# A change to a kernel

A Trainium2 kernel in raw Bass. Each change is traced through the code before it is run; then its result is given, and at the end why.

## The inputs

The reference program's inputs, by name, type and shape:

~~~text
x: float32 [32, 128, 512]
ctx_512: float32 [32, 128, 128]
g_xattn: float32 [1]
g_ffn: float32 [1]
L0_ffn_Wr: float32 [512, 7]
L0_ffn_br: float32 [7]
L0_ffn_gate_bias: float32 [7]
L0_ffn_Wup: float32 [7, 512, 512]
L0_ffn_bup: float32 [7, 512]
L0_ffn_Wgate: float32 [7, 512, 512]
L0_ffn_bgate: float32 [7, 512]
L0_ffn_Wdown: float32 [7, 512, 512]
L0_ffn_bdown: float32 [7, 512]
L0_ffn_Wsu: float32 [512, 512]
L0_ffn_bsu: float32 [512]
L0_ffn_Wsg: float32 [512, 512]
L0_ffn_bsg: float32 [512]
L0_ffn_Wsd: float32 [512, 512]
L0_ffn_bsd: float32 [512]
~~~

## The kernel

This version passes the check below. Parts that the changes do not touch are left out, as marked.

~~~python
import concourse.bass as bass
from concourse import mybir
from contextlib import ExitStack
import numpy as np
F32 = mybir.dt.float32
F16 = mybir.dt.float16
I32 = mybir.dt.int32
ALU = mybir.AluOpType
ACT = mybir.ActivationFunctionType
AX = mybir.AxisListType
P = 128
NB = 32
HID = 512
KT = HID // P
# ... lines 15 to 21 left out
E_R = 7
E_ALL = 8
TT = 256
# ... lines 25 to 27 left out
SLOT_TILES = NB * P * 2 // TT + E_R - 1
SH_TILES = NB * P // TT
SH_A = SH_TILES // 2
# ... lines 31 to 37 stand in the diff
        return
    eng.wait_ge(sem, value)
def program(nc, a, out):
    ctx = ExitStack()
    phase = ExitStack()
    with ctx:
        def sb(name, shape, dt, where=ctx):
            return where.enter_context(nc.sbuf_tensor(name, shape, dt))
        def sem(name):
            return ctx.enter_context(nc.semaphore(name))
# ... lines 48 to 54 stand in the diff
        tri = sb("tri", [P, P], F16)
        one16 = sb("one16", [P, P], F16)
        gts = sb("gts", [P, 2], F32)
        tg = sb("tg", [P, 2], F32)
        st1 = sb("st1", [P, NB, 6], F32)
        mv1 = sb("mv1", [P, NB, 2], F32)
        ln = sb("ln", [P, 6, NB], F32)
        ln2 = sb("ln2", [P, 6, NB], F32)
        st2 = sb("st2", [P, NB, 6], F32)
        mv2 = sb("mv2", [P, NB, 2], F32)
        eps = sb("eps", [P, 1], F32)
        wr32 = sb("wr32", [P, KT, E_R], F32)
# ... lines 67 to 76 stand in the diff
        xn32 = sa("xn32", [P, 2, HID], F32)
        qcat = sa("qcat", [P, 2, NH, 4, D], F16)
        kcat = sa("kcat", [P, 2, NKV, 2, 4, D], F16)
        qT = sa("qT", [P, 2, BLK, P], F16)
        kT = sa("kT", [P, 2, NKV, P], F16)
        negm = sa("negm", [P, 2, UNITS, HPU], F16)
# ... lines 83 to 96 left out
        msum = sa("msum", [P, NB, 8], F16)
        mx = sa("mx", [P, NB], F32)
        rev8 = sa("rev8", [P, 8], F32)
        sel = sa("sel", [P, 2, NB], F32)
        ex = sa("ex", [P, 2, NB], F32)
        e8 = sa("e8", [P, 6, 8], F32)
# ... lines 103 to 111 stand in the diff
        bd = sb("bd", [P, 2, HID], F32)
        xs = sb("xs", [P, 2, 2, 2 * HID], F16)
        xT = sb("xT", [P, 2, 2, KT, TT], F16)
        u32 = sb("u32", [P, 2, KT, TT], F32)
        uhl = sb("uhl", [P, 2, KT, TT], F16)
        sl = sb("sl", [P, KT, TT], F32)
        g32 = sb("g32", [P, KT, TT], F32)
# ... lines 119 to 126 stand in the diff
                  "xn_ready kh_ready qh_ready k_split v_ready q_split tk_done tq0_done tq1_done kT_ready qT0_ready qT1_ready "
                  "plo_g plo_v m_done max_done t_done exp_done pv_done att_ready x1_ready rec_done st2_ready "
                  "w64_ready whi_ready wlo_ready "
# ... lines 130 to 136 stand in the diff
        w_out = [sem(f"w_out{j}") for j in range(2)]
        x2_out = [sem(f"x2_out{j}") for j in range(2)]
# ... lines 139 to 148 stand in the diff
        Ob = PS[3]
        Rb16 = [Rb[:, j, :].bitcast(F16).rearrange("p (n c) -> p n c", c=P) for j in range(2)]
        Obv = [Ob[:, j, 0:(NH // 2) * (D + 1)].rearrange("p (h c) -> p h c", c=D + 1) for j in range(2)]
        LG = PS[0][:, 0, 0:NB * 8].rearrange("p (b e) -> p b e", e=8)
        def over_batches(eng, body):
            body(0, 0, True, False)
            body(0, 1, False, False)
            body(1, 0, False, False)
            with eng.Fori(1, NB // 2 - 1) as i:
# ... lines 158 to 163 stand in the diff
            n = NB // XC
            for c in range(XC):
                sp.dma_start(X[:, c * n:(c + 1) * n, :], xv[:, c * n:(c + 1) * n, :]).then_inc(x_in[c], 16)
                if c == 0:
                    sp.dma_start(C[:, :, :], a["ctx"].rearrange("b t d -> t b d")).then_inc(S["ctx_in"], 16)
                    sp.dma_start(gts[:, 0:1], a["g_xattn"].unsqueeze(0).to_broadcast([P, 1])).then_inc(S["const_in"], 16)
                    sp.dma_start(gts[:, 1:2], a["g_ffn"].unsqueeze(0).to_broadcast([P, 1])).then_inc(S["const_in"], 16)
                    sp.dma_start(brb[:, :], a["br"].unsqueeze(0).to_broadcast([P, E_R])).then_inc(S["const_in"], 16)
                    sp.dma_start(gbb[:, :], a["gbias"].unsqueeze(0).to_broadcast([P, E_R])).then_inc(S["const_in"], 16)
                    sp.dma_start(wr32[:, :, :], a["wr"].rearrange("(k p) e -> p k e", p=P)).then_inc(S["wr_in"], 16)
            def load_w(b, par):
                sp.dma_start(wst[:, par, :, :], a["wall"][b]).then_inc(w_in[par], 16)
            def store_w(half, par, last):
                b = 2 * half + par
                sp.wait_ge(S["wlo_ready"], b + 1)
# ... lines 179 to 185 left out
            with sp.Fori(0, NB // KT - 1) as e:
                for j in range(KT):
                    sp.wait_ge(S["wlo_ready"], KT * e + j + 1)
# ... lines 189 to 193 left out
            def store_x2(i):
                for par in range(2):
                    b = 2 * i + par
                    sp.wait_ge(S["x2l_ready"], b + 1)
                    sp.wait_ge(S["x2h_ready"], b + 1)
                    sp.dma_start(xnd[bass.ds(b * P, P), :], xhl[:, par, :, :].rearrange("p h c -> p (h c)")).then_inc(x2_out[par], 16)
            with sp.Fori(0, NB // 2) as i:
                store_x2(i)
            sp.wait_ge(S["phaseC"], 1)
            for par in range(2):
# ... lines 204 to 276 stand in the diff
            def link(ins):
                cp[0] += 1
                ins.then_inc(S["chainp"], 1)
                g.wait_ge(S["chainp"], cp[0])
# ... lines 281 to 283 left out
            g.affine_select(out=id32[:, :], in_=id32[:, :], compare_op=ALU.not_equal, fill=1.0, base=0,
                            pattern=[[-1, P]], channel_multiplier=1).then_inc(S["id_ready"], 1)
            g.wait_ge(S["id_ready"], 2)
            g.tensor_copy(id16[:, :], id32[:, :]).then_inc(S["id_ready"], 1)
            g.affine_select(out=tri[:, :], in_=one16[:, :], compare_op=ALU.is_gt, fill=0.0, base=0,
                            pattern=[[1, P]], channel_multiplier=-1).then_inc(S["id_ready"], 1)
# ... lines 290 to 292 left out
            g.wait_ge(S["vone"], 4)
            for par in range(2):
                g.memset(kcat[:, par, :, :, 3, 0:1], 1.0).then_inc(S["vone"], 1)
# ... lines 296 to 304 stand in the diff
            g.dma_start(idd.rearrange("(c p) o -> c (p o)", p=P), idr[:, :]).then_inc(S["idz"], 16)
            def split_kq(half, par):
                b = 2 * half + par
                g.wait_ge(S["kh_ready"], b + 1)
                cv = C[:, bass.ds(b, 1), :].rearrange("p o (h d) -> p (o h) d", d=D)
                g.tensor_tensor(kcat[:, par, :, :, 1, :], cv.unsqueeze(2).to_broadcast([P, NKV, 2, D]),
                                kcat[:, par, :, :, 0, :], ALU.subtract).then_inc(S["k_split"], 1)
                g.wait_ge(S["qh_ready"], b + 1)
                g.wait_ge(S["xn_ready"], b + 1)
                g.tensor_tensor(qcat[:, par, :, 0, :], xn32[:, par, :].rearrange("p (h d) -> p h d", d=D),
                                qcat[:, par, :, 1, :], ALU.subtract).then_inc(S["q_split"], 1)
            def low_p(half, par, u):
                g.wait_ge(S["exp_done"], 2 * (UNITS * (2 * half + par) + u + 1))
                g.tensor_tensor(Ps[:, u % 2, 1, :, :], Pt[:, u % 2, :, :], Ps[:, u % 2, 0, :, :], ALU.subtract).then_inc(S["plo_g"], 1)
            def residual(half, par):
                b = 2 * half + par
                g.wait_ge(S["att_ready"], 2 * b + 2)
                xv = X[:, bass.ds(b, 1), :].rearrange("p o c -> p (o c)")
                g.tensor_tensor(xv, xv, att[:, par, :], ALU.add).then_inc(S["x1_ready"], 1)
            def weights_lo(half, par):
                b = 2 * half + par
                g.wait_ge(S["whi_ready"], b + 1)
                g.tensor_tensor(whl[:, par, :, 1, :], wst[:, par, :, :], whl[:, par, :, 0, :], ALU.subtract).then_inc(S["wlo_ready"], 1)
# ... lines 328 to 340 left out
            def low2(i, first):
                for par in range(2):
# ... lines 343 to 345 left out
                    g.tensor_tensor(xhl[:, par, 1, :], xn32[:, par, :], xhl[:, par, 0, :], ALU.subtract).then_inc(S["x2l_ready"], 1)
            low2(0, True)
            with g.Fori(1, NB // 2) as i:
                low2(i, False)
# ... lines 350 to 408 stand in the diff
            act.activation(tg[:, :], gts[:, :], ACT.Tanh).then_inc(S["tanh_done"], 1)
            act.wait_ge(S["id_ready"], 1)
            act.wait_ge(S["var1"], 1)
# ... lines 412 to 416 left out
            def high(half, par):
# ... lines 418 to 424 left out
                act.activation(qcat[:, par, :, 1:3, :], X[:, bass.ds(b, 1), :].rearrange("p o (h d) -> p (o h) d", d=D).unsqueeze(2).to_broadcast([P, NH, 2, D]),
                               ACT.Identity, bias=ln[:, 1, bass.ds(b, 1)], scale=ln[:, 0, bass.ds(b, 1)]).then_inc(S["qh_ready"], 1)
# ... lines 427 to 461 left out
            def norm2(i, first):
                for par in range(2):
# ... lines 464 to 467 left out
                    act.activation(xhl[:, par, 0, :], X[:, bass.ds(b, 1), :].rearrange("p o c -> p (o c)"),
                                   ACT.Identity, bias=ln2[:, 1, bass.ds(b, 1)], scale=ln2[:, 0, bass.ds(b, 1)]).then_inc(S["x2h_ready"], 1)
# ... lines 470 to 473 left out
            act.activation(ex[:, :, :], sel[:, :, :], ACT.Exp).then_inc(S["rt_exp"], 1)
            act.wait_ge(S["phaseC"], 1)
            def evac_x(i, par):
                act.wait_ge(S["xt_done"], 2 * i + 1)
# ... lines 478 to 488 stand in the diff
                                             bias=bb[:, par, 0, m:m + 1], scale=1.0 / WS)
                    ins.then_inc(S["u_ready"], 2 // 2)
            def gate_out(i, par):
                for hf in range(2):
                    act.wait_ge(S["l2_done"], 2 * i + hf + 1)
                    need(act, S["g_ready"], 2 * i - 1 + hf)
                    for m in range(2 * hf, 2 * hf + 2):
# ... lines 496 to 519 stand in the diff
            def link(ins):
                cv[0] += 1
                ins.then_inc(S["chain"], 1)
                v.wait_ge(S["chain"], cv[0])
            n = NB // XC
            v.wait_ge(S["wr_in"], 16)
            v.tensor_scalar(wr32[:, :, :], wr32[:, :, :], WS, None, ALU.mult).then_inc(S["wrs_ready"], 1)
# ... lines 527 to 547 left out
            v.tensor_tensor(wrs[:, 1, :, :], wr32[:, :, :], wrs[:, 0, :, :], ALU.subtract).then_inc(S["wrs_ready"], 1)
            def norm1(half, par):
                b = 2 * half + par
                need(v, S["q_split"], b - 1)
                v.tensor_scalar(xn32[:, par, :], X[:, bass.ds(b, 1), :].rearrange("p o c -> p (o c)"), ln[:, 0, bass.ds(b, 1)],
                                ln[:, 1, bass.ds(b, 1)], ALU.mult, ALU.add).then_inc(S["xn_ready"], 1)
# ... lines 554 to 561 left out
            def maxes(half, par, u):
                k = 2 * (UNITS * (2 * half + par) + u)
                for odd in range(2):
                    v.wait_ge(S["m_done"], k + odd + 1)
                    v.tensor_reduce(negm[:, par, u, odd * 4:odd * 4 + 4], Mb[:, odd, :].rearrange("p (j t) -> p j t", t=CTX),
                                    AX.X, ALU.max, negate=True).then_inc(S["max_done"], 1)
            def low_p(half, par, u):
                v.wait_ge(S["exp_done"], 2 * (UNITS * (2 * half + par) + u + 1))
                v.tensor_tensor(Ps[:, u % 2, 1, :, :], Pt[:, u % 2, :, :], Ps[:, u % 2, 0, :, :], ALU.subtract).then_inc(S["plo_v"], 1)
            def normalise(half, par, hf):
                b = 2 * half + par
                v.wait_ge(S["pv_done"], UNITS * b + 2 * hf + 2)
                v.reciprocal(rec[:, hf, :], Obv[hf][:, :, D]).then_inc(S["rec_done"], 1)
                v.wait_ge(S["rec_done"], 4 * b + 2 * hf + 1)
                v.tensor_scalar(rec[:, hf, :], rec[:, hf, :], tg[:, 0:1], None, ALU.mult).then_inc(S["rec_done"], 1)
                v.wait_ge(S["rec_done"], 4 * b + 2 * hf + 2)
                need(v, S["x1_ready"], b - 1)
                v.tensor_tensor(att[:, par, hf * 256:(hf + 1) * 256].rearrange("p (h d) -> p h d", d=D), Obv[hf][:, :, 0:D],
                                rec[:, hf, :].unsqueeze(2).to_broadcast([P, NH // 2, D]), ALU.mult).then_inc(S["att_ready"], 1)
# ... lines 581 to 625 left out
            def norm2(i, first):
                for par in range(2):
# ... lines 628 to 630 left out
                    v.tensor_scalar(xn32[:, par, :], X[:, bass.ds(b, 1), :].rearrange("p o c -> p (o c)"), ln2[:, 0, bass.ds(b, 1)],
                                    ln2[:, 1, bass.ds(b, 1)], ALU.mult, ALU.add).then_inc(S["x2n_ready"], 1)
# ... lines 633 to 662 left out
            v.tensor_tensor(msum[:, :, :], oh[:, 0, :, :], oh[:, 1, :, :], ALU.add).then_inc(S["rt_mask"], 1)
            link(v.tensor_tensor(mx[:, :], sel[:, 0, :], sel[:, 1, :], ALU.max))
            v.tensor_tensor(sel[:, :, :], sel[:, :, :], mx[:, :].unsqueeze(1).to_broadcast([P, 2, NB]), ALU.subtract).then_inc(S["rt_sel"], 1)
# ... lines 666 to 689 left out
            link(v.tensor_scalar(e8[:, 5, :], e8[:, 5, :], float(TT), None, ALU.mult))
            tot = dst
            link(v.tensor_tensor(tot[:, :, :], src[:, :, :], r1[:, :, :], ALU.subtract))
            link(v.tensor_tensor(tot[:, :, :], tot[:, :, :], over_b(e8[:, 5, :]), ALU.add))
            link(v.tensor_tensor(tot[:, :, :], tot[:, :, :], RNK, ALU.add))
# ... lines 695 to 712 stand in the diff
                need(v, S["l1_done"], 2 * i - 2)
                v.tensor_copy(xT[:, par, :, :, P:TT], PS[3][:, 1, :].bitcast(F16).rearrange("p (h k c) -> p h k c", h=2, k=KT)).then_inc(S["xTv_ready"], 1)
            def split_u(i, par):
                for hf in range(2):
                    ms = slice(2 * hf, 2 * hf + 2)
                    v.wait_ge(S["u_ready"], 2 * i + hf + 1)
                    need(v, S["l2_done"], 2 * i)
                    v.tensor_copy(uhl[:, 0, ms, :], u32[:, par, ms, :]).then_inc(S["uh_ready"], 1)
                    v.wait_ge(S["uh_ready"], 2 * i + hf + 1)
                    v.tensor_tensor(uhl[:, 1, ms, :], u32[:, par, ms, :], uhl[:, 0, ms, :], ALU.subtract).then_inc(S["ul_ready"], 1)
            def gating(i, par):
# ... lines 724 to 777 stand in the diff
            pe.wait_ge(S["vone"], 6)
            def tr_k(half, par):
                b = 2 * half + par
                pe.wait_ge(S["k_split"], b + 1)
                need(pe, S["qT1_ready"], b)
# ... lines 783 to 890 left out
            with pe.Fori(1, NB // 2) as i:
                gates(i, False)
            pe.wait_ge(S["rt_mask"], 1)
            pe.wait_ge(S["exp_done"], 2 * UNITS * NB)
# ... lines 895 to 905 stand in the diff
                    for n in range(2 * KT):
# ... lines 907 to 914 stand in the diff
                        for n, (w, x, k) in enumerate(TERMS):
# ... lines 916 to 930 stand in the diff
                    for n, (w, x, k) in enumerate(TERMS):
# ... lines 932 to 954 stand in the diff
    from concourse import mybir as _mybir
    from concourse.bass_utils import run_bass_kernel_spmd as _run
    def joined(routed, shared):
        return np.concatenate([np.asarray(routed), np.asarray(shared)[None]], axis=0)
# ... lines 959 to 961 left out
    bcol = cols.reshape(E_ALL, 2 * KT, P).transpose(0, 2, 1)
# ... lines 963 to 976 left out
~~~

## The check

Each version is built for the chip and then run in the instruction-level simulator with its race detector on. The run must end, and the outputs must be finite and agree with the reference within bounds. A version can fail by a data race, a semaphore race, a deadlock, NaN or inf, wrong values, a read of memory that it has not written, or a refusal by the build. The simulator fills memory that was never written with NaN and refuses most reads of bytes that still belong to an earlier tile.

## Change 1, to the kernel above

~~~diff
--- before.py
+++ after.py
@@ -31,7 +31,8 @@
 N_TILES = SLOT_TILES + SH_TILES
 SH_B0 = SH_A + SLOT_TILES
 R_COLS = SLOT_TILES * TT // P
-COLS = N_TILES * TT // P
+EARLY = NB * SH_A // SH_TILES
+SB = 4
 XC = 8
 def need(eng, sem, value):
     if isinstance(value, int) and value <= 0:
@@ -48,7 +49,7 @@
         wsc = nc.dram_tensor("wsc", (E_ALL, 3, P, KT * 2 * HID), F16, kind="Internal").ap()
         xnd = nc.dram_tensor("xnd", (NB * P, 2 * HID), F16, kind="Internal").ap()
         idd = nc.dram_tensor("idd", (R_COLS * P, 1), F32, kind="Internal").ap()
-        ysl = nc.dram_tensor("ysl", (COLS * P, HID), F32, kind="Internal").ap()
+        ysl = nc.dram_tensor("ysl", (SH_B0 * TT, HID), F32, kind="Internal").ap()
         X = sb("X", [P, NB, HID], F32)
         id16 = sb("id16", [P, P], F16)
         id32 = sb("id32", [P, P], F32)
@@ -67,10 +68,16 @@
         wrs = sb("wrs", [P, 2, KT, E_R], F16)
         brb = sb("brb", [P, E_R], F32)
         gbb = sb("gbb", [P, E_R], F32)
-        idx = sb("idx", [P, COLS], I32)
-        pos = sb("pos", [P, 2, NB], I32)
+        idx = sb("idx", [P, R_COLS], I32)
+        pos = sb("pos", [P, NB, 2], I32)
         prb = sb("prb", [P, 2, NB], F32)
         etab = sb("etab", [P, N_TILES], I32)
+        chg = sb("chg", [P, N_TILES], I32)
+        tok = sb("tok", [P, NB], F32)
+        idr = sb("idr", [R_COLS, P], F32)
+        rpos = sb("rpos", [P, NB, 2], I32)
+        sct = sb("sct", [P, 2, SB, 2], I32)
+        stk = sb("stk", [P, 2, SB], F32)
         def sa(name, shape, dt):
             return sb(name, shape, dt, phase)
         C = sa("C", [P, NB, NKV * D], F32)
@@ -103,9 +110,6 @@
         i8 = sa("i8", [P, 2, 8], I32)
         it = sa("it", [P, SLOT_TILES], F32)
         ef = sa("ef", [P, 2, SLOT_TILES], F32)
-        tok = sa("tok", [P, NB], F32)
-        idr = sa("idr", [R_COLS, P], F32)
-        ex_i = sa("ex_i", [P, 2, NB], I32)
         phase.close()
         wb = sb("wb", [P, 2, 3, KT, 2, HID], F16)
         bb = sb("bb", [P, 2, 2, KT], F32)
@@ -119,8 +123,9 @@
         ghl = sb("ghl", [P, 2, KT, TT], F16)
         ixr = sb("ixr", [P, 2, 2], I32)
         yb = sb("yb", [P, 2, 2, HID], F32)
-        yg = sb("yg", [P, 2, 3, HID], F32)
-        ob = sb("ob", [P, 2, HID], F32)
+        yg = sb("yg", [P, 4, 2, HID], F32)
+        ys = sb("ys", [P, 2, HID], F32)
+        ob = sb("ob", [P, 4, HID], F32)
         PS = [ctx.enter_context(nc.psum_tensor(f"PS{i}", [P, 2, 512], F32)) for i in range(4)]
         S = {}
         for n in ("ctx_in const_in wr_in id0 id_ready ones_ready vone tanh_done tg_free var1 std1 ln1_ready chain chainp "
@@ -130,7 +135,7 @@
                   "var2 std2 ln2_ready x2n_ready x2h_ready x2l_ready t2_done x2T_ready gate_done wrs_ready wrh_ready "
                   "rt_mask rt_cnt rt_sel rt_exp rt_pos rt_etab idz id_scat id_load idT idx_ready phaseC "
                   "xt_done xTa_ready xTv_ready l1_done l2_done l3_done u_ready uh_ready ul_ready s_ready g_ready gh_ready gl_ready y_ready "
-                  "ix_ready cmb_done").split():
+                  "ix_ready sct_ready cx").split():
             S[n] = sem(n)
         x_in = [sem(f"x_in{c}") for c in range(XC)]
         w_in = [sem(f"w_in{j}") for j in range(2)]
@@ -139,10 +144,13 @@
         wl_in = [[sem(f"wl_in{l}{j}") for j in range(2)] for l in range(3)]
         bi_in = [sem(f"bi_in{j}") for j in range(2)]
         xs_in = [sem(f"xs_in{j}") for j in range(2)]
+        xg_in = [sem(f"xg_in{j}") for j in range(2)]
         y_out = [sem(f"y_out{j}") for j in range(2)]
-        yg_in = [sem(f"yg_in{j}") for j in range(2)]
-        ysh_in = [sem(f"ysh_in{j}") for j in range(2)]
-        o_out = [sem(f"o_out{j}") for j in range(2)]
+        scat = [sem(f"scat{j}") for j in range(2)]
+        yg_in = [sem(f"yg_in{j}") for j in range(4)]
+        ys_in = [sem(f"ys_in{j}") for j in range(2)]
+        cmb = [sem(f"cmb{j}") for j in range(4)]
+        o_out = [sem(f"o_out{j}") for j in range(4)]
         block = ctx.enter_context(nc.Block())
         Mb, Tb = PS[0], PS[1]
         Rb = PS[2]
@@ -158,6 +166,28 @@
                 body(i, 1, False, False)
                 body(i + 1, 0, False, False)
             body(NB // 2 - 1, 1, False, True)
+        def loads(half):
+            if isinstance(half, int):
+                return min(max(1, half - SH_A // 2 + 2), SLOT_TILES // 2 + 2)
+            return half - SH_A // 2 + 2
+        def tokens(half, shared=None):
+            if shared is None:
+                shared = not SH_A // 2 <= half < SH_B0 // 2
+            if not shared:
+                return xg_in, 32 * (half - SH_A // 2 + 1)
+            late = isinstance(half, int) and half < SH_A // 2 or shared == "early"
+            return xs_in, 32 * (half + 1 if late else half - SLOT_TILES // 2 + 1)
+        def over_tiles(tile):
+            first, second = SH_A // 2, SH_B0 // 2
+            peeled = [0], [first - 1], [second - 1, second], [N_TILES // 2 - 1]
+            loops = [(lambda h: 1, lambda h: tokens(h, "early")), (loads, lambda h: tokens(h, False)),
+                     (lambda h: loads(N_TILES), lambda h: tokens(h, "late"))]
+            for n, halves in enumerate(peeled):
+                for half in halves:
+                    for par in range(2):
+                        tile(half, par, loads, tokens)
+                if n < 3:
+                    yield halves[-1] + 1, peeled[n + 1][0], *loops[n]
         @block.sync
         def _(sp):
             xv = a["x"].rearrange("b p d -> p b d")
@@ -204,73 +234,87 @@
                 sp.wait_ge(w_out[par], 16 * (NB // 2))
             def expert(i):
                 return sp.value_load(etab[0:1, bass.ds(i, 1)], min_val=0, max_val=E_ALL - 1)
-            def load_layer(l, e, par):
+            def other(i):
+                return {"cond": sp.value_load(chg[0:1, bass.ds(i, 1)], min_val=0, max_val=1)}
+            def load_layer(l, e, par, cond):
                 sp.dma_start(wb[:, par, l, :, :, :].rearrange("p k h c -> p (k h c)"),
-                             wsc[bass.ds(e, 1), l].rearrange("o p r -> (o p) r")).then_inc(wl_in[l][par], 16)
-            def load_bias(e, par):
+                             wsc[bass.ds(e, 1), l].rearrange("o p r -> (o p) r"), **cond).then_inc(wl_in[l][par], 16)
+            def load_bias(e, par, cond):
                 sp.dma_start(bb[:, par, :, :].rearrange("p l k -> p (l k)"),
-                             a["bcol"][bass.ds(e, 1)].rearrange("o p r -> (o p) r")).then_inc(bi_in[par], 16)
-                sp.dma_start(bd[:, par, :], a["bdown"][bass.ds(e, 1), :].to_broadcast([P, HID])).then_inc(bi_in[par], 16)
+                             a["bcol"][bass.ds(e, 1)].rearrange("o p r -> (o p) r"), **cond).then_inc(bi_in[par], 16)
+                sp.dma_start(bd[:, par, :], a["bdown"][bass.ds(e, 1), :].to_broadcast([P, HID]), **cond).then_inc(bi_in[par], 16)
             def store_y(i, par):
                 sp.wait_ge(S["y_ready"], 2 * i + 2)
                 sp.dma_start(ysl[bass.ds(i * TT, TT), :].rearrange("(t p) c -> p t c", p=P), yb[:, par, :, :]).then_inc(y_out[par], 16)
+            def load_x(i, par, b):
+                need(sp, S["xt_done"], 2 * i - 2)
+                for t in range(2):
+                    sp.dma_start(xs[:, par, t, :], xnd[bass.ds((b + t) * P, P), :]).then_inc(xs_in[par], 16)
+            always = {}
             for i in range(2):
-                e = expert(i)
-                load_bias(e, i)
+                load_x(i, i, 2 * i)
                 for l in range(3):
-                    load_layer(l, e, i)
-            e = expert(2)
-            sp.wait_ge(S["l1_done"], 2)
-            load_layer(0, e, 0)
-            def tile(i, par, more2, more3):
-                if more2:
-                    e2 = expert(i + 2)
-                if more3:
+                    load_layer(l, E_R, i, always)
+                    if l == 0:
+                        load_bias(E_R, i, always)
+            with sp.Fori(0, SH_A // 2 - 1) as h:
+                for par in range(2):
+                    load_x(2 * h + par + 2, par, 4 * h + 2 * par + 4)
+                    store_y(2 * h + par, par)
+            def turn(i, par, cond2, cond3, xb=None):
+                e2 = expert(i + 2)
+                k2 = cond2(i + 2)
+                if cond3 is not None:
                     e3 = expert(i + 3)
-                if more2:
-                    sp.wait_ge(S["l2_done"], 2 * i + 2)
-                    load_layer(1, e2, par)
-                if more3:
+                    k3 = cond3(i + 3)
+                sp.wait_ge(S["l2_done"], 2 * i + 2)
+                load_layer(1, e2, par, k2)
+                if xb is not None:
+                    load_x(i + 2, par, xb)
+                if cond3 is not None:
                     sp.wait_ge(S["l1_done"], 2 * i + 4)
-                    load_layer(0, e3, 1 - par)
-                if more2:
-                    sp.wait_ge(S["l3_done"], 2 * i + 2)
-                    load_layer(2, e2, par)
+                    load_layer(0, e3, 1 - par, k3)
+                sp.wait_ge(S["l3_done"], 2 * i + 2)
+                load_layer(2, e2, par, k2)
                 store_y(i, par)
-                if more2:
-                    load_bias(e2, par)
-            with sp.Fori(0, N_TILES // 2 - 2) as h:
-                tile(2 * h, 0, True, True)
-                tile(2 * h + 1, 1, True, True)
-            for i in range(N_TILES - 4, N_TILES):
-                tile(i, i % 2, i + 2 < N_TILES, i + 3 < N_TILES)
-            for par in range(2):
-                sp.wait_ge(y_out[par], 16 * (N_TILES // 2))
-            def load_sh(b, base, par):
-                sp.dma_start(yg[:, par, 2, :], ysl[bass.ds(base + b * P, P), :]).then_inc(ysh_in[par], 16)
-            def put(b, par):
-                sp.wait_ge(S["cmb_done"], b + 1)
-                sp.dma_start(out[b].rearrange("p c -> p c") if isinstance(b, int) else out[bass.ds(b, 1)].rearrange("o p c -> (o p) c"),
-                             ob[:, par, :]).then_inc(o_out[par], 16)
-            load_sh(0, 0, 0)
-            load_sh(1, 0, 1)
-            half = NB // 2
-            with sp.Fori(0, half // 2 - 1) as h:
-                for par in range(2):
-                    put(2 * h + par, par)
-                    load_sh(2 * h + par + 2, 0, par)
-            off = SH_B0 * TT - half * P
-            for par in range(2):
-                put(half - 2 + par, par)
-                load_sh(half + par, off, par)
-            with sp.Fori(half // 2, half - 1) as h:
-                for par in range(2):
-                    put(2 * h + par, par)
-                    load_sh(2 * h + par + 2, off, par)
-            for par in range(2):
-                put(NB - 2 + par, par)
-            for par in range(2):
-                sp.wait_ge(o_out[par], 16 * (NB // 2))
+                load_bias(e2, par, k2)
+            def yes(i):
+                return always
+            e = expert(SH_A)
+            sp.wait_ge(S["l1_done"], 2 * SH_A - 2)
+            load_layer(0, e, 0, always)
+            turn(SH_A - 2, 0, yes, yes)
+            turn(SH_A - 1, 1, yes, other)
+            with sp.Fori(SH_A // 2, SH_B0 // 2 - 1) as h:
+                for par in range(2):
+                    turn(2 * h + par, par, other, other)
+            turn(SH_B0 - 2, 0, other, other, EARLY)
+            turn(SH_B0 - 1, 1, other, None, EARLY + 2)
+            def early_rows(n):
+                for k in range(2):
+                    need(sp, cmb[k], n)
+                    sp.dma_start(ys[:, k, :], ysl[bass.ds((2 * n + k) * P, P), :]).then_inc(ys_in[k], 16)
+            def puts(n):
+                for slot in range(4):
+                    sp.wait_ge(cmb[slot], n + 1)
+                    b = 2 * n + slot % 2 + (EARLY if slot >= 2 else 0)
+                    sp.dma_start(out[bass.ds(b, 1)].rearrange("o p c -> (o p) c"), ob[:, slot, :]).then_inc(o_out[slot], 16)
+            n_late = SH_TILES - SH_A
+            load_x(SH_B0 + 2, 0, EARLY + 4)
+            early_rows(0)
+            def late(j, par, more):
+                if more:
+                    load_x(SH_B0 + j + 2, par, EARLY + 2 * j + 4)
+                puts(j - 1)
+                early_rows(j)
+            with sp.Fori(0, n_late // 2 - 2) as h:
+                late(2 * h + 1, 1, True)
+                late(2 * h + 2, 0, True)
+            for j in range(n_late - 3, n_late):
+                late(j, j % 2, j + 2 < n_late)
+            puts(n_late - 1)
+            for slot in range(4):
+                sp.wait_ge(o_out[slot], 16 * n_late)
         @block.gpsimd
         def _(g):
             cp = [0]
@@ -296,9 +340,6 @@
             g.iota(tok[:, :], pattern=[[P, NB]], base=0, channel_multiplier=1, allow_small_or_imprecise_dtypes=True).then_inc(S["id_ready"], 1)
             g.iota(rev8[:, :], pattern=[[-1, 8]], base=8, channel_multiplier=0, allow_small_or_imprecise_dtypes=True).then_inc(S["id_ready"], 1)
             g.iota(it[:, :], pattern=[[1, SLOT_TILES]], base=0, channel_multiplier=0, allow_small_or_imprecise_dtypes=True).then_inc(S["id_ready"], 1)
-            ca = SH_A * TT // P
-            g.iota(idx[:, 0:ca], pattern=[[P, ca]], base=0, channel_multiplier=1).then_inc(S["idx_ready"], 1)
-            g.iota(idx[:, COLS - ca:COLS], pattern=[[P, ca]], base=ca * P, channel_multiplier=1).then_inc(S["idx_ready"], 1)
             g.memset(etab[:, 0:SH_A], E_R).then_inc(S["idx_ready"], 1)
             g.memset(etab[:, SH_B0:N_TILES], E_R).then_inc(S["idx_ready"], 1)
             link(g.memset(idr[:, :], 0.0))
@@ -350,59 +391,58 @@
             g.wait_ge(S["idz"], 16)
             g.wait_ge(S["rt_pos"], 1)
             g.wait_ge(S["id_ready"], 7)
-            for b in range(NB):
-                for k in range(2):
-                    g.indirect_dma_start(out=idd, out_offset=bass.IndirectOffsetOnAxis(ap=ex_i[:, k, b:b + 1], axis=0),
-                                         in_=tok[:, b:b + 1], in_offset=None).then_inc(S["id_scat"], 16)
+            def scatter(h, first):
+                for j in range(2):
+                    if not first:
+                        g.wait_ge(scat[j], 16 * 2 * SB * h)
+                        g.nop(nofuse=True)
+                    g.tensor_copy(sct[:, j, :, :], rpos[:, bass.ds((2 * h + j) * SB, SB), :]).then_inc(S["sct_ready"], 1)
+                    g.tensor_copy(stk[:, j, :], tok[:, bass.ds((2 * h + j) * SB, SB)]).then_inc(S["sct_ready"], 1)
+                    g.wait_ge(S["sct_ready"], 4 * h + 2 * j + 2)
+                    g.nop(nofuse=True)
+                    for b in range(SB):
+                        for k in range(2):
+                            g.indirect_dma_start(out=idd, out_offset=bass.IndirectOffsetOnAxis(ap=sct[:, j, b, k:k + 1], axis=0),
+                                                 in_=stk[:, j, b:b + 1], in_offset=None).then_inc(scat[j], 16)
+            scatter(0, True)
+            with g.Fori(1, NB // SB // 2) as h:
+                scatter(h, False)
+            for j in range(2):
+                g.wait_ge(scat[j], 16 * NB)
+            g.dma_start(idr[:, :], idd.rearrange("(c p) o -> c (p o)", p=P)).then_inc(S["id_load"], 16)
             for par in range(2):
                 g.wait_ge(x2_out[par], 16 * (NB // 2))
-            g.wait_ge(S["id_scat"], 16 * 2 * NB)
-            g.dma_start(idr[:, :], idd.rearrange("(c p) o -> c (p o)", p=P)).then_inc(S["id_load"], 16)
-            g.wait_ge(S["idx_ready"], 5)
             g.wait_ge(S["phaseC"], 1)
+            g.wait_ge(S["idx_ready"], 3)
             def gather(i, par):
-                need(g, S["xt_done"], 2 * i - 2)
+                g.wait_ge(S["xt_done"], 2 * i - 2)
                 g.nop(nofuse=True)
-                g.tensor_copy(ixr[:, par, :], idx[:, bass.ds(2 * i, 2)]).then_inc(S["ix_ready"], 1)
-                g.wait_ge(S["ix_ready"], i + 1)
+                g.tensor_copy(ixr[:, par, :], idx[:, bass.ds(2 * (i - SH_A), 2)]).then_inc(S["ix_ready"], 1)
+                g.wait_ge(S["ix_ready"], i - SH_A + 1)
                 g.nop(nofuse=True)
                 for t in range(2):
                     g.indirect_dma_start(out=xs[:, par, t, :], out_offset=None, in_=xnd,
-                                         in_offset=bass.IndirectOffsetOnAxis(ap=ixr[:, par, t:t + 1], axis=0)).then_inc(xs_in[par], 16)
-            def g_lo(i):
-                for hf in range(2):
-                    g.wait_ge(S["gh_ready"], 2 * i + hf + 1)
-                    g.tensor_tensor(ghl[:, 1, 2 * hf:2 * hf + 2, :], g32[:, 2 * hf:2 * hf + 2, :],
-                                    ghl[:, 0, 2 * hf:2 * hf + 2, :], ALU.subtract).then_inc(S["gl_ready"], 1)
-            gather(0, 0)
-            gather(1, 1)
-            g_lo(0)
-            gather(2, 0)
-            with g.Fori(0, N_TILES // 2 - 2) as h:
-                g_lo(2 * h + 1)
-                gather(2 * h + 3, 1)
-                g_lo(2 * h + 2)
-                gather(2 * h + 4, 0)
-            g_lo(N_TILES - 3)
-            gather(N_TILES - 1, 1)
-            g_lo(N_TILES - 2)
-            g_lo(N_TILES - 1)
+                                         in_offset=bass.IndirectOffsetOnAxis(ap=ixr[:, par, t:t + 1], axis=0)).then_inc(xg_in[par], 16)
+            with g.Fori(SH_A // 2, SH_B0 // 2) as h:
+                for par in range(2):
+                    gather(2 * h + par, par)
             for par in range(2):
-                g.wait_ge(y_out[par], 16 * (N_TILES // 2))
-            def fetch(b, par):
-                g.nop(nofuse=True)
-                g.tensor_copy(ixr[:, par, :].unsqueeze(2), pos[:, :, bass.ds(b, 1)]).then_inc(S["ix_ready"], 1)
-                g.wait_ge(S["ix_ready"], N_TILES + b + 1)
-                g.nop(nofuse=True)
-                for k in range(2):
-                    g.indirect_dma_start(out=yg[:, par, k, :], out_offset=None, in_=ysl,
-                                         in_offset=bass.IndirectOffsetOnAxis(ap=ixr[:, par, k:k + 1], axis=0)).then_inc(yg_in[par], 16)
-            fetch(0, 0)
-            fetch(1, 1)
-            with g.Fori(1, NB // 2) as h:
-                for par in range(2):
-                    g.wait_ge(S["cmb_done"], 2 * h + par - 1)
-                    fetch(2 * h + par, par)
+                g.wait_ge(y_out[par], 16 * (SH_B0 // 2))
+            def fetch(n):
+                for slot in range(4):
+                    b = 2 * n + slot % 2 + (EARLY if slot >= 2 else 0)
+                    if not isinstance(n, int):
+                        g.wait_ge(cmb[slot], n)
+                        g.nop(nofuse=True)
+                    g.tensor_copy(ixr[:, slot % 2, :].unsqueeze(1), pos[:, bass.ds(b, 1), :]).then_inc(S["ix_ready"], 1)
+                    g.wait_ge(S["ix_ready"], SLOT_TILES + 4 * n + slot + 1)
+                    g.nop(nofuse=True)
+                    for k in range(2):
+                        g.indirect_dma_start(out=yg[:, slot, k, :], out_offset=None, in_=ysl,
+                                             in_offset=bass.IndirectOffsetOnAxis(ap=ixr[:, slot % 2, k:k + 1], axis=0)).then_inc(yg_in[slot], 16)
+            fetch(0)
+            with g.Fori(1, SH_TILES - SH_A) as n:
+                fetch(n)
         @block.scalar
         def _(act):
             act.wait_ge(S["const_in"], 64)
@@ -478,11 +518,11 @@
                 need(act, S["l1_done"], 2 * i - 2)
                 act.activation(xT[:, par, :, :, 0:P], PS[3][:, 0, :].bitcast(F16).rearrange("p (h k c) -> p h k c", h=2, k=KT),
                                ACT.Copy).then_inc(S["xTa_ready"], 1)
-            def up_out(i, par):
+            def up_out(i, par, n_loads):
                 for hf in range(2):
                     act.wait_ge(S["l1_done"], 2 * i + hf + 1)
                     if hf == 0:
-                        act.wait_ge(bi_in[par], 32 * (i // 2 + 1) if isinstance(i, int) else i_half[0] * 32 + 32)
+                        act.wait_ge(bi_in[par], 32 * n_loads)
                         need(act, S["g_ready"], 2 * i - 2)
                     for m in range(2 * hf, 2 * hf + 2):
                         ins = act.activation(u32[:, par, m, :], PS[0][:, hf, bass.ds((m % 2) * TT, TT)], ACT.Identity,
@@ -496,24 +536,20 @@
                         ins = act.activation(sl[:, m, :], PS[1][:, hf, bass.ds((m % 2) * TT, TT)], ACT.Silu,
                                              bias=bb[:, par, 1, m:m + 1], scale=1.0 / WS)
                     ins.then_inc(S["s_ready"], 1)
-            i_half = [0]
             evac_x(0, 0)
-            up_out(0, 0)
-            def tile(half, par, last):
+            up_out(0, 0, 1)
+            def tile(half, par, loads_of, tokens_of):
                 i = 2 * half + par
+                last = isinstance(i, int) and i == N_TILES - 1
                 if not last:
                     evac_x(i + 1, 1 - par)
                 gate_out(i, par)
                 if not last:
-                    i_half[0] = half + par
-                    up_out(i + 1, 1 - par)
-            tile(0, 0, False)
-            tile(0, 1, False)
-            with act.Fori(1, N_TILES // 2 - 1) as h:
-                tile(h, 0, False)
-                tile(h, 1, False)
-            tile(N_TILES // 2 - 1, 0, False)
-            tile(N_TILES // 2 - 1, 1, True)
+                    up_out(i + 1, 1 - par, loads_of(half + par))
+            for lo, hi, *of in over_tiles(tile):
+                with act.Fori(lo, hi) as h:
+                    tile(h, 0, *of)
+                    tile(h, 1, *of)
         @block.vector
         def _(v):
             cv = [0]
@@ -695,18 +731,17 @@
             for k in range(2):
                 link(v.tensor_tensor(r1[:, :, :], tot[:, :, :], oh[:, k, :, :], ALU.mult))
                 link(v.tensor_reduce(sel[:, k, :], r1[:, :, :], AX.X, ALU.add))
-            v.tensor_copy(ex_i[:, :, :], sel[:, :, :]).then_inc(S["rt_pos"], 1)
+            v.tensor_copy(rpos[:, :, :].rearrange("p b k -> p k b"), sel[:, :, :]).then_inc(S["rt_pos"], 1)
             link(v.tensor_scalar(sel[:, :, :], sel[:, :, :], float(SH_A * TT), None, ALU.add))
-            link(v.tensor_copy(pos[:, :, :], sel[:, :, :]))
+            link(v.tensor_copy(pos[:, :, :].rearrange("p b k -> p k b"), sel[:, :, :]))
             link(v.memset(ef[:, 0, :], 0.0))
             for e in range(E_R):
                 link(v.scalar_tensor_tensor(out=ef[:, (e + 1) % 2, :], in0=it[:, :], scalar=e8[:, ends, e:e + 1],
                                             in1=ef[:, e % 2, :], op0=ALU.is_ge, op1=ALU.add))
             link(v.tensor_scalar(ef[:, 0, :], ef[:, E_R % 2, :], float(E_R - 1), None, ALU.min))
             link(v.tensor_copy(etab[:, SH_A:SH_B0], ef[:, 0, :]))
-            v.wait_ge(S["idT"], 1)
-            v.tensor_copy(idx[:, SH_A * TT // P:COLS - (SH_TILES - SH_A) * TT // P], PS[0][:, 1, 0:R_COLS]).then_inc(S["idx_ready"], 1)
-            v.wait_ge(S["idx_ready"], 5)
+            v.wait_ge(S["idx_ready"], 2)
+            link(v.tensor_tensor(chg[:, 2:N_TILES], etab[:, 2:N_TILES], etab[:, 0:N_TILES - 2], ALU.not_equal))
             v.memset(mx[:, :], 0.0).then_inc(S["phaseC"], 1)
             def evac_x(i, par):
                 v.wait_ge(S["xt_done"], 2 * i + 2)
@@ -724,54 +759,78 @@
                 for hf in range(2):
                     ms = slice(2 * hf, 2 * hf + 2)
                     v.wait_ge(S["s_ready"], 2 * i + hf + 1)
-                    need(v, S["gl_ready"], 2 * i)
                     v.tensor_tensor(g32[:, ms, :], sl[:, ms, :], u32[:, par, ms, :], ALU.mult).then_inc(S["g_ready"], 1)
                     v.wait_ge(S["g_ready"], 2 * i + hf + 1)
                     need(v, S["l3_done"], 2 * i)
                     v.tensor_copy(ghl[:, 0, ms, :], g32[:, ms, :]).then_inc(S["gh_ready"], 1)
-            def down_out(i, par, half):
+                    v.wait_ge(S["gh_ready"], 2 * i + hf + 1)
+                    v.tensor_tensor(ghl[:, 1, ms, :], g32[:, ms, :], ghl[:, 0, ms, :], ALU.subtract).then_inc(S["gl_ready"], 1)
+            def down_out(i, par, stored):
                 for t in range(2):
                     v.wait_ge(S["l3_done"], 2 * i + t + 1)
-                    if t == 0 and not (isinstance(i, int) and i < 2):
-                        v.wait_ge(y_out[par], 16 * half)
+                    if t == 0:
+                        need(v, y_out[par], 16 * stored)
                     v.scalar_tensor_tensor(out=yb[:, par, t, :], in0=PS[2][:, t, :], scalar=1.0 / WS, in1=bd[:, par, :],
                                            op0=ALU.mult, op1=ALU.add).then_inc(S["y_ready"], 1)
+            def step_of(n, k):
+                for slot in range(4):
+                    b = 2 * n + slot % 2 + (EARLY if slot >= 2 else 0)
+                    xv = X[:, bass.ds(b, 1), :].rearrange("p o c -> p (o c)")
+                    if k < 2:
+                        if k == 0:
+                            v.wait_ge(yg_in[slot], 32 * n + 32)
+                        else:
+                            v.wait_ge(S["cx"], 8 * n + slot + 1)
+                        v.scalar_tensor_tensor(out=xv, in0=yg[:, slot, k, :], scalar=prb[:, k, bass.ds(b, 1)], in1=xv,
+                                               op0=ALU.mult, op1=ALU.add).then_inc(S["cx"], 1)
+                        continue
+                    v.wait_ge(S["cx"], 8 * n + 4 + slot + 1)
+                    if slot < 2:
+                        v.wait_ge(ys_in[slot], 16 * n + 16)
+                    else:
+                        v.wait_ge(S["y_ready"], 2 * (SH_B0 + n) + 2)
+                    need(v, o_out[slot], 16 * n)
+                    shared = ys[:, slot, :] if slot < 2 else yb[:, yb_par[0], slot - 2, :]
+                    v.scalar_tensor_tensor(out=ob[:, slot, :], in0=shared, scalar=tg[:, 1:2], in1=xv,
+                                           op0=ALU.mult, op1=ALU.add).then_inc(cmb[slot], 1)
+            yb_par = [0]
             evac_x(0, 0)
             split_u(0, 0)
-            def tile(half, par, last):
+            def tile(half, par, stored, beside=None):
                 i = 2 * half + par
+                last = isinstance(i, int) and i == N_TILES - 1
                 if not last:
                     evac_x(i + 1, 1 - par)
                 gating(i, par)
+                if beside is not None:
+                    step_of(beside, 0)
                 if not last:
                     split_u(i + 1, 1 - par)
-                down_out(i, par, half)
-            tile(0, 0, False)
-            tile(0, 1, False)
-            with v.Fori(1, N_TILES // 2 - 1) as h:
-                tile(h, 0, False)
-                tile(h, 1, False)
-            tile(N_TILES // 2 - 1, 0, False)
-            tile(N_TILES // 2 - 1, 1, True)
-            def combine(h, first):
-                for par in range(2):
-                    b = 2 * h + par
-                    xv = X[:, bass.ds(b, 1), :].rearrange("p o c -> p (o c)")
-                    v.wait_ge(yg_in[par], 32 * h + 32)
-                    v.scalar_tensor_tensor(out=xv, in0=yg[:, par, 0, :], scalar=prb[:, 0, bass.ds(b, 1)], in1=xv,
-                                           op0=ALU.mult, op1=ALU.add).then_inc(S["rec_done"], 1)
-                    v.wait_ge(S["rec_done"], 4 * NB + 2 * b + 1)
-                    v.scalar_tensor_tensor(out=xv, in0=yg[:, par, 1, :], scalar=prb[:, 1, bass.ds(b, 1)], in1=xv,
-                                           op0=ALU.mult, op1=ALU.add).then_inc(S["rec_done"], 1)
-                    v.wait_ge(S["rec_done"], 4 * NB + 2 * b + 2)
-                    v.wait_ge(ysh_in[par], 16 * h + 16)
-                    if not first:
-                        v.wait_ge(o_out[par], 16 * h)
-                    v.scalar_tensor_tensor(out=ob[:, par, :], in0=yg[:, par, 2, :], scalar=tg[:, 1:2], in1=xv,
-                                           op0=ALU.mult, op1=ALU.add).then_inc(S["cmb_done"], 1)
-            combine(0, True)
-            with v.Fori(1, NB // 2) as h:
-                combine(h, False)
+                if beside is not None:
+                    yb_par[0] = 1 - par
+                    step_of(beside, 1)
+                    step_of(beside, 2)
+                down_out(i, par, stored)
+            for par in range(2):
+                tile(0, par, 0)
+            with v.Fori(1, SH_A // 2 - 1) as h:
+                for par in range(2):
+                    tile(h, par, h)
+            v.wait_ge(S["idT"], 1)
+            v.tensor_copy(idx[:, :], PS[2][:, 0, 0:R_COLS]).then_inc(S["idx_ready"], 1)
+            with v.Fori(SH_A // 2 - 1, SH_B0 // 2) as h:
+                for par in range(2):
+                    tile(h, par, h)
+            tile(SH_B0 // 2, 0, SH_B0 // 2)
+            tile(SH_B0 // 2, 1, SH_B0 // 2, 0)
+            with v.Fori(SH_B0 // 2 + 1, N_TILES // 2 - 1) as h:
+                for par in range(2):
+                    tile(h, par, SH_B0 // 2, 2 * h + par - SH_B0 - 1)
+            for par in range(2):
+                tile(N_TILES // 2 - 1, par, SH_B0 // 2, N_TILES - 2 + par - SH_B0 - 1)
+            yb_par[0] = (N_TILES - 1) % 2
+            for k in range(3):
+                step_of(SH_TILES - SH_A - 1, k)
         @block.tensor
         def _(pe):
             pe.wait_ge(S["id_ready"], 4)
@@ -895,11 +954,9 @@
             mv = msum[:, :, :].rearrange("p b e -> p (b e)")
             pe.matmul(PS[1][:, 0, 0:NB * 8], tri[:, :], mv, start=True, stop=True).then_inc(S["rt_cnt"], 1)
             pe.matmul(PS[1][:, 1, 0:NB * 8], one16[:, :], mv, start=True, stop=True).then_inc(S["rt_cnt"], 1)
-            pe.wait_ge(S["id_load"], 16)
-            pe.transpose(PS[0][:, 1, 0:R_COLS], idr[:, :], id32[0:R_COLS, 0:R_COLS]).then_inc(S["idT"], 1)
             pe.wait_ge(S["phaseC"], 1)
-            def tr_x(i, par, half):
-                pe.wait_ge(xs_in[par], 32 * (half + 1))
+            def tr_x(i, par, come):
+                pe.wait_ge(come[0][par], come[1])
                 for t in range(2):
                     need(pe, S["xTv_ready"] if t else S["xTa_ready"], i)
                     src = PS[3][:, t, :].bitcast(F16).rearrange("p (n c) -> p n c", c=P)
@@ -907,8 +964,8 @@
                         ins = pe.transpose(src[:, n, :], xs[:, par, t, n * P:(n + 1) * P], id16[:, :])
                     ins.then_inc(S["xt_done"], 1)
             TERMS = [(w, x, k) for w, x in ((0, 0), (0, 1), (1, 0)) for k in range(KT)]
-            def feature_layer(l, bank, rhs, i, par, half, free, done):
-                pe.wait_ge(wl_in[l][par], 16 * (half + 1))
+            def feature_layer(l, bank, rhs, i, par, n_loads, free, done):
+                pe.wait_ge(wl_in[l][par], 16 * n_loads)
                 for hf in range(2):
                     need(pe, free, 2 * i - 1 + hf)
                     for m in range(2 * hf, 2 * hf + 2):
@@ -916,15 +973,15 @@
                             ins = pe.matmul(bank[:, hf, (m % 2) * TT:(m % 2 + 1) * TT], wb[:, par, l, k, w, m * P:(m + 1) * P],
                                             rhs(x, k), start=(n == 0), stop=(n == len(TERMS) - 1))
                     ins.then_inc(done, 1)
-            def up(i, par, half):
+            def up(i, par, n_loads):
                 pe.wait_ge(S["xTa_ready"], i + 1)
                 pe.wait_ge(S["xTv_ready"], i + 1)
-                feature_layer(0, PS[0], lambda x, k: xT[:, par, x, k, :], i, par, half, S["u_ready"], S["l1_done"])
-            def gate_l(i, par, half):
+                feature_layer(0, PS[0], lambda x, k: xT[:, par, x, k, :], i, par, n_loads, S["u_ready"], S["l1_done"])
+            def gate_l(i, par, n_loads):
                 pe.wait_ge(S["ul_ready"], 2 * i + 2)
-                feature_layer(1, PS[1], lambda x, k: uhl[:, x, k, :], i, par, half, S["s_ready"], S["l2_done"])
-            def down(i, par, half):
-                pe.wait_ge(wl_in[2][par], 16 * (half + 1))
+                feature_layer(1, PS[1], lambda x, k: uhl[:, x, k, :], i, par, n_loads, S["s_ready"], S["l2_done"])
+            def down(i, par, n_loads):
+                pe.wait_ge(wl_in[2][par], 16 * n_loads)
                 pe.wait_ge(S["gl_ready"], 2 * i + 2)
                 for t in range(2):
                     need(pe, S["y_ready"], 2 * i - 1 + t)
@@ -932,23 +989,27 @@
                         ins = pe.matmul(PS[2][:, t, :], ghl[:, x, k, t * P:(t + 1) * P], wb[:, par, 2, k, w, :],
                                         start=(n == 0), stop=(n == len(TERMS) - 1))
                     ins.then_inc(S["l3_done"], 1)
-            tr_x(0, 0, 0)
-            up(0, 0, 0)
-            def tile(half, par, last):
+            tr_x(0, 0, tokens(0))
+            up(0, 0, 1)
+            def tile(half, par, loads_of, tokens_of):
                 i = 2 * half + par
-                if not last:
-                    tr_x(i + 1, 1 - par, half + par)
-                gate_l(i, par, half)
-                if not last:
-                    up(i + 1, 1 - par, half + par)
-                down(i, par, half)
-            tile(0, 0, False)
-            tile(0, 1, False)
-            with pe.Fori(1, N_TILES // 2 - 1) as h:
-                tile(h, 0, False)
-                tile(h, 1, False)
-            tile(N_TILES // 2 - 1, 0, False)
-            tile(N_TILES // 2 - 1, 1, True)
+                last = isinstance(i, int) and i == N_TILES - 1
+                if isinstance(i, int) and i == SH_A - 2:
+                    pe.wait_ge(S["id_load"], 16)
+                    pe.wait_ge(S["y_ready"], 2 * i)
+                    pe.transpose(PS[2][:, 0, 0:R_COLS], idr[:, :], id32[0:R_COLS, 0:R_COLS]).then_inc(S["idT"], 1)
+                if not last:
+                    tr_x(i + 1, 1 - par, tokens_of(half + par))
+                gate_l(i, par, loads_of(half))
+                if not last:
+                    up(i + 1, 1 - par, loads_of(half + par))
+                if isinstance(i, int) and i == SH_A - 2:
+                    pe.wait_ge(S["idx_ready"], 3)
+                down(i, par, loads_of(half))
+            for lo, hi, *of in over_tiles(tile):
+                with pe.Fori(lo, hi) as h:
+                    tile(h, 0, *of)
+                    tile(h, 1, *of)
 def kernel(x, ctx_512, g_xattn, g_ffn, L0_ffn_Wr, L0_ffn_br, L0_ffn_gate_bias, L0_ffn_Wup, L0_ffn_bup, L0_ffn_Wgate,
            L0_ffn_bgate, L0_ffn_Wdown, L0_ffn_bdown, L0_ffn_Wsu, L0_ffn_bsu, L0_ffn_Wsg, L0_ffn_bsg, L0_ffn_Wsd, L0_ffn_bsd):
     import concourse.bacc as _bacc
~~~

### Trace

1. The hunks in order.
 - Constants: `COLS` goes; EARLY and SB come in. NB=32, SLOT_TILES=38, SH_TILES=16, SH_A=8, N_TILES=54, SH_B0=46, R_COLS=76, EARLY=16.
 - `ysl` shrinks to 46·256 rows.
 - `idx` shrinks; `pos` is relaid as [P,NB,2]. `chg`, `rpos`, `sct`, `stk` are new. `tok` and `idr` become persistent and `ex_i` goes.
 - `yg` and `ob` get four slots and `ys` is new. `ixr` stays [P,2,2].
 - Semaphores `xg_in`, `scat`, `ys_in`, `cmb`, `cx`, `sct_ready` are new.
 - Helpers `loads`, `tokens`, `over_tiles`.
 - Sync: early and late tokens come by plain loads, and weight loads become conditional.
 - GpSimd: looped scatter, a gather for routed tiles only, a four-slot `fetch`.
 - Scalar: load counts.
 - Vector: `phaseC` no longer waits for `idT`; low halves of gating move here; the combine is interleaved.
 - Tensor: the id transpose moves into PS[2] at tile 6.

2. Load counts. Halves 0–3 use 1 load per parity. `loads(4)`=2 and `loads(23)`=min(21,21)=21. The loads run for tiles 0/1 and then for tiles 8..47, that is 1+20=21 per parity. The counts agree, provided a conditional DMA still increments when skipped; nothing printed contradicts that. `chg[:, 2:N_TILES]` is read first at index 9, so columns 0 and 1 are never read. chg[9] compares expert 7 against a routed expert and gives 1. This closes.

3. Token counts. Early halves wait `xs_in` at 32..128. Half 23 waits 32·(23-19+1)=160, the fifth pair of loads. Routed half 4 waits `xg_in` 32 and half 22 waits 608=32·19. Refill of xs waits `xt_done` 2i-2, which for tile 8 is 14: tile 6 is transposed. Late tile 46 waits 90, which is tile 44. This closes.

4. The id transpose. The PE at i=6 waits `y_ready` 12, so tile 5 is out of PS[2]; it writes PS[2][:,0], then holds `down(6)` for `idx_ready` 3. Vector has by then finished tiles 0..5 plus `split_u(6)`, and copies `idx` before `evac_x(7)`. The increments are two memsets and one copy, so 3 is reached. No cycle appears.

5. The combine. Vector tile 47 runs beside 0 with yb_par 0, tile 48 beside 1 with yb_par 1, tiles 52 and 53 beside 5 and 6, and the tail is 7 with parity 1. `cx` grows 8 per n: step 1 waits 8n+slot+1 and step 2 waits 8n+slot+5. yb[0] is read in tile 47 before `down_out(48)`, and Vector's own `g_ready` waits in `gating(48)` stand between the two. ob waits `o_out` 16n, and ys is refilled after cmb n. These close.

6. Early ysl rows and xnd. Does Sync read xnd before its stores landed? Early tiles read blocks 0–15, and late tiles read blocks 16–31 after `xt_done` of routed tiles, which follows GpSimd's `g.wait_ge(x2_out[par], 16 * (NB // 2))`. Blocks 0–15 rest on the reuse waits for xhl in omitted lines. Early ysl rows are covered by vector's `y_out` waits ahead of later `y_ready` counts. No fault is shown here.

7. What went with `idT`. In the earlier code `x2_out` at 256 preceded `id_load`, then `idT`, then `idx_ready` 5, then `phaseC`. Now `phaseC` follows `v.wait_ge(S["idx_ready"], 2)` and the etab chain alone, while GpSimd waits `x2_out` separately after its scatter. After `phaseC`, Sync waits only `w_out` before `load_x` and `load_layer`. The last stores, blocks 30 and 31, read `xhl[:, par, :, :]`. xhl is declared in the omitted lines 83–96, between phase buffers; if it is a phase buffer, phase C buffers may be placed on its bytes. The Trainium skill's DMA page says two DMAs on one queue are not ordered without a completion wait. This is an open overwrite hazard whose addresses are not printed.

8. Scatter. `sct[:, j]` is rewritten only after `scat[j]` ≥ 128h, that is after all eight DMAs of the previous turn with that j. The final wait is 512=4·128. Offsets and values are therefore held until their DMAs end. This closes.

9. Gather. `ixr[:, par, :]` is rewritten for tile i after `xt_done` 2i-2; that transpose waited for `xg_in` of tile i-2, so the DMAs reading those offsets are over. `ix_ready` reaches i-8+1, ending at 38. This closes.

10. `fetch`. There are four slots, but the offsets go through `ixr[:, slot % 2, :]`. With n=0 there is no wait at all between slots.
 - Slot 0 copies pos[0] into ixr[:,0], waits `ix_ready` 39, and issues two indirect DMAs with offsets `ixr[:, 0, k:k+1]`, completing on yg_in[0].
 - Slot 1 does the same in ixr[:,1] at 40.
 - Slot 2 then runs `g.tensor_copy(ixr[:, 0, :]..., pos[:, 16])`.
 
 Does anything hold that write until slot 0's DMAs are finished with the offsets? The preceding waits are `ix_ready` 39 and 40, which count tensor copies only. yg_in[0] is waited on by vector, not by GpSimd. At a middle trip, n=3, slot 2 waits `cmb[2]` ≥ 3, which vector gives for n=2; that too says nothing of slot 0's gather for n=3. The last trip, n=7, is the same, and slot 3 over slot 1 repeats it.

11. Could issue order close it? The offset tensor is an operand of the DMA, and a DMA's end is known only by its full semaphore count on the DMA page. The Trainium skill does not say that indices are consumed at issue. The GPSIMD page warns that consecutive Pool instructions are not a barrier between cores: descriptors are emitted by a pair of cores while the copy runs on all eight. The write to ixr[:,0] is thus unordered with the read of offsets. The old `fetch` had `cmb_done` between two uses of a parity, which implied yg_in; that wait has no equivalent across slots 0 and 2.

12. Space. Phase C tiles sum to about 192 KiB (X 64, wb 48, yg 16, and so on) and the printed small constants add several KiB, below about 208. No refusal is indicated.

13. Weighing. Slot counts, semaphore thresholds and the moved transpose hold. The rewrite of `ixr` inside one `fetch` is met on every trip, beginning at n=0, and no line orders it. The weakened `phaseC` is a second possible race, depending on addresses. Both are of one kind. If the offsets are taken at issue and the last x2 stores do not overlap, the version could still pass. The forecast is a data race on memory.

Verdict before the run: it fails with a data race (chance of passing: 27 in 100).

### Result

The version failed with a data race.

~~~text
RaceCondition: Single-core race (core 0)
WRITE(ixr) without proper synchronization with prior op READ(ixr) that updates yg_in0 to 16, but this WRITE only waited on yg_in0 >= 0.
Prior Instruction I-1493 :  PL DMACopy out=[dt.float32@yg_set:[[4096, 128], [1, 512]]] in=[dt.float32@ysl_set:[[512, 11776], [1, 512]], dt.int32@ixr_set:[[4, 128], [1, 1]], R[Pool_last_index_1491]] queue=qPoolDynamic mode=Copy oob_is_err=True cce_op=AluOpType.bypass single_packet=False ant_dge_precooked=False  update:S[yg_in0]+=16
Current Instruction I-1506 :  PL TensorCopy out=[dt.int32@ixr_set:[[4, 128], [1, 2]]] in=[dt.int32@pos_set+32:[[64, 128], [1, 2]]]  update:S[ix_ready]++1
~~~

## Trying a fix

Step 10 found this fault. I-1493 is the slot 0 gather reading its offsets from `ixr[:, 0, :]`; I-1506, copying `pos` from offset 32 (block 16), is slot 2's rewrite. No wait covers `yg_in0`, so `ixr` needs one row per slot, as `yg` has.

~~~diff
--- before.py
+++ after.py
@@ -122,5 +122,5 @@
         g32 = sb("g32", [P, KT, TT], F32)
         ghl = sb("ghl", [P, 2, KT, TT], F16)
-        ixr = sb("ixr", [P, 2, 2], I32)
+        ixr = sb("ixr", [P, 4, 2], I32)
         yb = sb("yb", [P, 2, 2, HID], F32)
         yg = sb("yg", [P, 4, 2, HID], F32)
@@ -435,10 +435,10 @@
                         g.wait_ge(cmb[slot], n)
                         g.nop(nofuse=True)
-                    g.tensor_copy(ixr[:, slot % 2, :].unsqueeze(1), pos[:, bass.ds(b, 1), :]).then_inc(S["ix_ready"], 1)
+                    g.tensor_copy(ixr[:, slot, :].unsqueeze(1), pos[:, bass.ds(b, 1), :]).then_inc(S["ix_ready"], 1)
                     g.wait_ge(S["ix_ready"], SLOT_TILES + 4 * n + slot + 1)
                     g.nop(nofuse=True)
                     for k in range(2):
                         g.indirect_dma_start(out=yg[:, slot, k, :], out_offset=None, in_=ysl,
-                                             in_offset=bass.IndirectOffsetOnAxis(ap=ixr[:, slot % 2, k:k + 1], axis=0)).then_inc(yg_in[slot], 16)
+                                             in_offset=bass.IndirectOffsetOnAxis(ap=ixr[:, slot, k:k + 1], axis=0)).then_inc(yg_in[slot], 16)
             fetch(0)
             with g.Fori(1, SH_TILES - SH_A) as n:
~~~

Within a trip each slot now has its own offsets. Across trips, `cmb[slot]` at n follows Vector's wait for `yg_in[slot]` at 32n, so both earlier gathers have ended. Before n=0, the `y_out` waits imply that the routed gathers are over. The cost is 16 bytes per partition, and no count moves. The remaining risk is a second fault in the combine or its stores that this race hid; the recounted thresholds make that less likely than a pass. Chance of passing: 80 in 100.

The patched version passed the check.

The run confirms that one offset pair per slot removes the reported race and that no other fault shows in the check; the patched version was not run on a chip. The patch cures the fault and gives up no overlap and no part of the change, only 16 bytes per partition. Waiting in `fetch` on `yg_in[slot - 2]` before the copies of slots 2 and 3 would also order them, by holding back later gathers.

## Why change 1 failed

The rule, from the message and the Trainium skill's DMA page: with no drain between, an indirect DMA's operands, its offsets included, may be overwritten by a compute instruction such as this copy only after the DMA's completion is shown, directly or through another engine, by a wait for the full count of its semaphore or by one that implies it. Before the change `fetch` waited for `cmb_done` at b - 1. That count covers block b - 2, the last user of the same parity, which Vector combines only after its gathers have landed.

Harm on a chip is unclear. The slot 1 copy's completion needs all eight cores, each of them FIFO, so slot 0's offsets, if they are read during descriptor generation, would already be taken when slot 2 rewrites them. The run does not show when a chip reads them.

The trace in hindsight. The forecast was right, and step 10 decided it. Step 2 is false in one point: "read first at index 9", with chg[9] as the value used. `turn(SH_A - 1, 1, yes, other)` takes `yes` for 9 and `other` for 10, so index 10 is the first read, comparing tiles 10 and 8. Step 10's "no wait at all between slots" is also too wide: the `ix_ready` waits that it names next stand between the slots, but they count only copies. Recounted and sound: 21 loads, 160, 608, 512, 38, 39, 40, about 192 KiB.

Steps 6 and 7 rested on left-out lines. The patched version keeps that `phaseC` order and those `xnd` reads and passes, so the checker finds no race in either.

To carry over. When a loop is widened from two slots to four, check every staging buffer, the DMA offset tensor included. Each reuse by a compute instruction, within a trip or across trips, must be ordered after the completion of the DMAs that used it last: with no drain between, by a wait on their semaphore or by one that implies it. Widening the buffer moves the reuse to the next trip, where such a wait may already stand.
